# A change to a kernel

A Trainium2 kernel in raw Bass. Each change is traced through the code before it is run; then its result is given, and at the end why.

## The kernel

This version passes the check below. Parts that the changes do not touch are left out, as marked.

~~~python
from contextlib import ExitStack
import concourse.bass as bass
from concourse import mybir
ALU = mybir.AluOpType
ACT = mybir.ActivationFunctionType
F32 = mybir.dt.float32
BF16 = mybir.dt.bfloat16
F32R = mybir.dt.float32r
AX_X = mybir.AxisListType.X
P = 128
H = 16
DH = P // H
N = 256
TB = N // P
# ... lines 15 to 30 left out
BIG = 1e15
# ... lines 32 to 35 left out
ROWS = 32
def after(engine, semaphore, count):
    if isinstance(count, int) and count <= 0:
        return
    engine.wait_ge(semaphore, count)
# ... lines 41 to 44 left out
class Names:
    def __init__(self, nc, stack):
        self.nc, self.stack = nc, stack
    def sb(self, name, shape, dt=F32):
        return self.stack.enter_context(self.nc.sbuf_tensor(name, shape, dt))
    def ps(self, name, shape, dt=F32):
        return self.stack.enter_context(self.nc.psum_tensor(name, shape, dt))
    def sem(self, name):
        return self.stack.enter_context(self.nc.semaphore(name))
def load_and_fold(nc, io, keep, tiles):
    with ExitStack() as stack:
# ... lines 56 to 78 left out
        def transposes(sources, dst, parts=P):
# ... lines 80 to 108 left out
        with nc.Block() as block:
            @block.sync
            def _(sp):
                sp.dma_start(keep.ident, io["consts"][:, C_IDENT:C_IDENT + P]).then_inc(consts_in, 16)
# ... lines 113 to 141 left out
                for dst, src in loads:
                    sp.dma_start(dst, src).then_inc(weights_in, 16)
# ... lines 144 to 171 left out
            def _(dve):
# ... lines 173 to 177 left out
                for n, (parts, cols, items, dst) in enumerate(jobs):
                    i = n % 4
                    dve.wait_ge(bank_full[i], count_at[i][n])
                    src = bank[i][0:parts, 0:cols]
                    scale = float(P) ** -0.5
                    if isinstance(dst, tuple):
                        hi, lo = dst
                        src = src.rearrange("p (a b) -> p a b", a=hi.shape[1])
# ... lines 186 to 188 left out
                        ins = nc.vector.scalar_tensor_tensor(out=lo, in0=src, scalar=scale, in1=hi, op0=ALU.mult,
                                                             op1=ALU.subtract)
                    else:
                        if len(dst.shape) == 3:
                            src = src.rearrange("p (a b) -> p a b", a=dst.shape[1])
                        if n < H // 4:
                            src, dst = src[:, :, 0:P - 1], dst[:, :, 0:P - 1]
                        ins = nc.vector.tensor_copy(dst, src)
                    ins.then_inc(bank_read[i], 1)
# ... lines 198 to 202 left out
            def _(act):
# ... lines 204 to 206 left out
                for n, (parts, cols, items, dst) in enumerate(jobs):
                    if isinstance(dst, tuple):
                        act.wait_ge(bank_full[n % 4], count_at[n % 4][n])
                        src = bank[n % 4][0:parts, 0:cols].rearrange("p (a b) -> p a b", a=dst[0].shape[1])
# ... lines 211 to 230 left out
def causal_attention(nc, keep, batches):
    pairs = batches // 2
    PT = 2 * TB
    W2 = 2 * N
    GH = 4
    GROUPS = H // GH
# ... lines 237 to 240 left out
    BACK_AT, ATTN_AT, PROJECT_AT = 5, 10, 12
    NORM_AT, XTURN_AT, VALUES_AT = 10, 14, 16
    with ExitStack() as stack:
# ... lines 244 to 263 left out
        o_ps = m.ps("o_ps0", [P, 512])
        misc = m.ps("misc0", [P, 512])
# ... lines 266 to 268 left out
        v_ready, v_done = m.sem("v_ready"), m.sem("v_done")
        g_ready, g_taken, g_rounded, g_split = m.sem("g_ready"), m.sem("g_taken"), m.sem("g_rounded"), m.sem("g_split")
        s_ready, max_done, exp_done = m.sem("s_ready"), m.sem("max_done"), m.sem("exp_done")
        p_turned, pT_done, pv_done = m.sem("p_turned"), m.sem("pT_done"), m.sem("pv_done")
        o_copied, o_turned, rec_done, attn_done = m.sem("o_copied"), m.sem("o_turned"), m.sem("rec_done"), m.sem("attn_done")
# ... lines 274 to 285 left out
        def pe_turn_x(pe, p):
            pe.wait_ge(xh_done, (p + 1) * PT)
            after(pe, res_done, p - 1)
            for t in range(PT):
                last = nc.tensor.transpose(misc[:, t * P:(t + 1) * P], xh[:, t, :], keep.ident)
            last.then_inc(xh_turned, 1)
# ... lines 292 to 331 left out
        def pe_values(pe, p, s, i):
            u, kind = divmod(s, 3)
            g, a = divmod(u, 2)
            pe.wait_ge(pT_done, p * SLOTS + s + 1)
            if a == 0 and kind == 1:
                after(pe, o_copied, p * GROUPS + g)
                if g == 0:
                    pe.wait_ge(v_done, p + 1)
            for q in (2 * kind - 2, 2 * kind - 1):
                out = o_ps[q * ROWS:(q + 1) * ROWS, a * N:(a + 1) * N]
                h = g * GH + q
                nc.tensor.matmul(out, v[:, i, a * TB, h, :], pT[:, u % 2, q, 0:2, :], start=True, stop=False,
                                 skip_group_check=True)
                last = nc.tensor.matmul(out[:, P:N], v[:, i, a * TB + 1, h, :], pT[:, u % 2, q, 2, :], start=False,
                                        stop=True, skip_group_check=True)
            last.then_inc(pv_done, 1)
        def pe_turn_back(pe, p, t, makes):
            pe.wait_ge(o_copied, (p + 1) * GROUPS)
            pe.wait_ge(v_done, makes)
# ... lines 351 to 354 left out
            last.then_inc(o_turned, 1)
# ... lines 356 to 366 left out
        def act_xT(act, p):
            act.wait_ge(xh_turned, p + 1)
            after(act, v_ready, p)
            after(act, x_split, p)
            nc.scalar.copy(xTs[:, :], misc[:, :]).then_inc(xTs_done, 1)
        def act_values(act, p, i):
            act.wait_ge(v_ready, p + 1)
            after(act, pv_done, (p - 1) * 2 * UNITS)
            nc.scalar.copy(v[:, i, :, :, 0:DH], misc[:, :].rearrange("p (t h e) -> p t h e", t=PT, h=H)
                           ).then_inc(v_done, 1)
        def act_fold(act, p, h):
            act.wait_ge(g_ready, p * H + h + 1)
            after(act, g_split, p * H + h - 1)
            nc.scalar.copy(g_all[:, h % 2, :], g_ps[:, :]).then_inc(g_taken, 1)
        def act_exp(act, p, s):
# ... lines 382 to 384 left out
            for q in range(4 if kind == 0 else 2):
                at = slice(q, q + 1) if kind == 0 else slice(2 * q, 2 * q + 2)
# ... lines 387 to 390 left out
        def act_attnT(act, p):
            act.wait_ge(attn_turned, p + 1)
            after(act, proj_ready, p)
            nc.scalar.copy(attnT[:, :], misc[:, :]).then_inc(attnT_done, 1)
# ... lines 395 to 418 left out
        def dve_norm(dve, p):
            after(dve, xh_turned, p)
            for t in range(PT):
                n = p * PT + t
                nc.vector.tensor_scalar(xh[:, t, 0:P - 1], keep.x[:, n, 0:P - 1], keep.mv[:, n, 0:1], keep.rstd_col(n),
                                        ALU.subtract, ALU.mult).then_inc(xh_done, 1)
# ... lines 425 to 431 left out
        def dve_turned(dve, p, s):
# ... lines 433 to 435 left out
            dst = pT[:, u % 2, :, 0, :] if kind == 0 else pT[:, u % 2, heads_of(s), 1:3, :]
            src = t_ps[s % 2][:, :]
            src = src.rearrange("p (h n) -> p h n", h=GH) if kind == 0 else src.rearrange("p (h c n) -> p h c n", h=2, c=2)
            nc.vector.tensor_copy(dst, src).then_inc(pT_done, 1)
        def dve_copy_o(dve, p, g):
            dve.wait_ge(pv_done, (p * GROUPS + g + 1) * 4)
            after(dve, o_turned, p * PT)
            nc.vector.tensor_copy(o[:, :, g, :], o_ps[:, :].rearrange("p (a n) -> p a n", a=2)).then_inc(o_copied, 1)
        def dve_normalise(dve, p, t):
            dve.wait_ge(o_turned, p * PT + t + 1)
            by_head = misc[:, :].rearrange("p (h r) -> p h r", h=H)
            nc.vector.reciprocal(rec[:, t, :], by_head[:, :, DH]).then_inc(rec_done, 1)
# ... lines 448 to 473 left out
        END = pairs - 1
        with nc.Block() as block:
# ... lines 476 to 515 left out
            def _(act):
# ... lines 517 to 520 left out
                def body(p, i, first, last):
                    for s in range(SLOTS):
# ... lines 523 to 526 left out
                        if not first and s == ATTN_AT:
                            act_attnT(act, p - 1)
                        if not last:
                            if s == XTURN_AT:
                                act_xT(act, p + 1)
                            if s == VALUES_AT:
                                act_values(act, p + 1, 1 - i)
                over_turns(act, body)
                act_attnT(act, END)
            @block.gpsimd
            def _(pool):
                nc.gpsimd.memset(xh[:, :, P - 1:P], 1.0).then_inc(set_up, 1)
                nc.gpsimd.memset(ones[:, :], 1.0).then_inc(cleared, 1)
                nc.gpsimd.memset(v[:, :, :, :, DH:ROWS], 0.0).then_inc(cleared, 1)
                pool.wait_ge(cleared, 2)
                nc.gpsimd.memset(v[:, :, :, :, DH:VW], 1.0).then_inc(set_up, 2)
# ... lines 543 to 558 left out
            def _(dve):
                dve_norm(dve, 0)
                def body(p, i, first, last):
                    for s in range(SLOTS):
# ... lines 563 to 566 left out
                        if lagged % 6 == 5 and (lagged >= 0 or not first):
                            done = at_lag(p, s, VALUE_LAG)
                            dve_copy_o(dve, done[0], done[1] // 6)
                        if not first:
                            if BACK_AT <= s < BACK_AT + PT:
                                dve_normalise(dve, p - 1, s - BACK_AT)
                            if s == PROJECT_AT:
                                dve_residual(dve, p - 1)
                            if s == PROJECT_AT + 1:
# ... lines 576 to 579 left out
                for s in range(SLOTS - TURN_LAG, SLOTS):
                    dve_turned(dve, END, s)
                dve_copy_o(dve, END, GROUPS - 1)
                for t in range(PT):
                    dve_normalise(dve, END, t)
                dve_residual(dve, END)
                dve_stats(dve, END)
def over_pairs(engine, pairs, body):
# ... lines 588 to 590 left out
    if pairs > 2:
        with engine.Fori(2, pairs) as p:
            body(p, False)
def route(nc, keep, wide, tiles):
    pairs = tiles // (2 * TC)
    with ExitStack() as stack:
# ... lines 597 to 611 left out
        x_ps = [m.ps(f"x_ps{i}", [P, 512]) for i in range(2)]
        l_ps = [m.ps(f"l_ps{i}", [P, 512]) for i in range(2)]
# ... lines 614 to 617 left out
        with nc.Block() as block:
            @block.tensor
            def _(pe):
                def body(p, first):
                    for i in range(2):
# ... lines 623 to 627 left out
                        for t in range(TC):
                            last = nc.tensor.transpose(x_ps[i][:, t * P:(t + 1) * P], xh[:, i, t, :], keep.ident)
# ... lines 630 to 639 left out
            def _(act):
                def body(p, first):
                    for i in range(2):
# ... lines 643 to 646 left out
                        nc.scalar.copy(xTs[:, i, :], x_ps[i][:, :]).then_inc(xTs_done, 1)
                        act.wait_ge(xTs_done, c + 1)
                        nc.scalar.copy(wide.xT[:, c, :], xTs[:, i, :]).then_inc(xT_done, 1)
# ... lines 650 to 653 left out
            def _(dve):
                def norm(c, i):
                    for t in range(TC):
                        n = c * TC + t
                        nc.vector.tensor_scalar(xh[:, i, t, :], keep.x[:, n, :], keep.mv[:, n, 0:1],
                                                keep.rstd_col(n), ALU.subtract, ALU.mult).then_inc(xh_done, 1)
# ... lines 660 to 673 left out
                def then(ins):
                    steps[0] += 1
                    ins.then_inc(step, 1)
# ... lines 677 to 679 left out
                bias = keep.biases[:, R_EB:R_EB + E].unsqueeze(1).to_broadcast([P, tiles, E])
# ... lines 681 to 694 left out
                def ranks(values, rank, test, width):
                    for e in range(width):
                        ins = v.memset(rank[:, :, e:e + 1], float(width - 1 - e))
                    then(ins)
                    for d in range(1, width):
                        lo, hi = slice(0, width - d), slice(d, width)
# ... lines 701 to 706 left out
                then(v.tensor_tensor(grouped, grouped,
                                     gtest[:, :, :].rearrange("p t g -> p (t g)").unsqueeze(2)
                                     .to_broadcast([P, tiles * NG, EG]), ALU.mult))
                ranks(choice, rank, test, E)
                then(v.scalar_tensor_tensor(out=test[:, :, :], in0=rank[:, :, :], scalar=float(TOP_K),
                                            in1=score[:, :, :], op0=ALU.is_lt, op1=ALU.mult))
# ... lines 713 to 715 left out
                then(v.scalar_tensor_tensor(out=rank[:, :, :], in0=test[:, :, :], scalar=SCALING,
                                            in1=inv[:, :].unsqueeze(2).to_broadcast([P, tiles, E]),
                                            op0=ALU.mult, op1=ALU.mult))
# ... lines 719 to 725 left out
def experts(nc, keep, wide, tiles):
    pairs = tiles // (2 * TC)
    chunks = 2 * pairs
    with ExitStack() as stack:
# ... lines 730 to 737 left out
        g_ps = [m.ps(f"eg_ps{i}", [P, 512]) for i in range(2)]
        u_ps = [m.ps(f"eu_ps{i}", [P, 512]) for i in range(2)]
        w_ps = [m.ps(f"ew_ps{i}", [P, 512]) for i in range(2)]
        wT_ps = m.ps("wT_ps", [P, 1024], BF16)
        y_ps = m.ps("y_ps", [P, 512])
# ... lines 743 to 747 left out
        with nc.Block() as block:
            @block.tensor
            def _(pe):
# ... lines 751 to 758 left out
                def down(n, j, q, c, first):
# ... lines 760 to 762 left out
                    for t in range(TC):
                        last = nc.tensor.matmul(y_ps[:, t * P:(t + 1) * P], inter[:, q, t * P:(t + 1) * P],
                                                keep.downT[:, j, :], start=(j == 0 and t == 0),
                                                stop=(j == BLOCKS - 1), skip_group_check=True)
# ... lines 767 to 802 left out
            def _(act):
                def copy_weights(c, i):
                    act.wait_ge(w_turned, c + 1)
                    after(act, w_ready, (c - 1) * PAIRS)
                    nc.scalar.copy(wT[:, i, :], wT_ps[0:PARTS * E, 0:CHUNK]).then_inc(wT_done, 1)
# ... lines 808 to 822 left out
            def _(dve):
# ... lines 824 to 840 left out
                def body(p, first):
                    for i in range(2):
                        c = 2 * p + i
                        for j in range(BLOCKS):
# ... lines 845 to 859 left out
                            if j < PAIRS:
                                nc.vector.tensor_tensor(gated[:, q, :], u_ps[q][:, :], act_g[:, q, :],
                                                        ALU.mult).then_inc(gated_done, 1)
                                dve.wait_ge(gated_done, c * PAIRS + j + 1)
                                dve.wait_ge(w_ready, c * PAIRS + j + 1)
                                nc.vector.tensor_tensor(inter[:, q, :], w_ps[q][:, :], gated[:, q, :],
                                                        ALU.mult).then_inc(inter_done, 1)
                            else:
                                nc.vector.tensor_tensor(inter[:, q, :], u_ps[q][:, :], act_g[:, q, :],
                                                        ALU.mult).then_inc(inter_done, 1)
# ... lines 870 to 876 left out
                statistics(chunks - 1)
def hyperbolic_attention(nc, keep, batches):
    GROUP = 4
    GROUPS = H // GROUP
    HP = H // 2
    PITCH = 64
    DROWS = 3 * DH + 4
    IROW, IROWS = 32, 6
# ... lines 885 to 894 stand in the diff
        xTs = m.sb("xTs3", [P, N])
        vst = m.sb("vst", [P, TB, P])
        sq = m.sb("sq", [P, TB, 2 * P])
        norm2 = m.sb("norm2", [P, TB, 2, H])
        gap = m.sb("gap", [P, TB, 2, H])
        sides = m.sb("sides", [P, 2, TB, 2, H])
        signs = m.sb("signs", [P, 2, TB, 2, H])
        inverse = m.sb("inverse", [P, 2, TB, 2, H])
        far = m.sb("far", [P, 2, TB, H])
        rows = m.sb("rows", [P, 2, TB, H, PITCH], F32R)
        rowsT = m.sb("rowsT", [P, HP, 2, N], F32R)
        u = m.sb("u", [P, 2, HP, 2 * W2])
        spare = m.sb("spare", [P, SPARE, 2 * W2])
        v = m.sb("v3", [P, 2, TB, H, ROWS])
        o = m.sb("o3", [P, GROUPS, N])
# ... lines 910 to 919 stand in the diff
        xh_done, xh_turned, xT_done, qkv_ready = S_("xh_done3"), S_("xh_turned3"), S_("xT_done3"), S_("qkv_ready")
        hi_done, qkv_taken = S_("hi_done"), S_("qkv_taken")
        norm2_done, split_done, gap_done = S_("norm2_done"), S_("split_done"), S_("gap_done")
# ... lines 923 to 929 stand in the diff
        def spare_user(b, p):
            return (b, p - SPARE) if p >= SPARE else (b - 1, p + SPARE if p + SPARE < HP else p)
        def next_pair(b, p, one_after):
            if p + 1 < HP:
                return b, p + 1
            return (b + 1, 0) if one_after else None
        def pe_turn_x(pe, b):
            pe.wait_ge(xh_done, (b + 1) * TB)
            after(pe, res_done, b - 3)
            after(pe, hi_done, b * TB)
            after(pe, qkv_taken, b * TB)
            for j in range(TB):
                last = nc.tensor.transpose(misc[:, j * P:(j + 1) * P], xh[:, j, :], keep.ident)
            last.then_inc(xh_turned, 1)
        def pe_qkv(pe, b, j):
            pe.wait_ge(xT_done, b + 1)
            after(pe, hi_done, b * TB + j)
            after(pe, qkv_taken, b * TB + j)
            nc.tensor.matmul(misc[:, 0:3 * P], xTs[:, j * P:(j + 1) * P], keep.qkvoT[:, 0:3, :], start=True,
                             stop=True).then_inc(qkv_ready, 1)
# ... lines 950 to 989 stand in the diff
            pe.wait_ge(hi_done, users * TB)
            pe.wait_ge(qkv_taken, users * TB)
            after(pe, attn_done, b * TB + j)
            for g in range(GROUPS):
                last = nc.tensor.transpose(misc[:, g * P:(g + 1) * P], o[:, g, j * P:(j + 1) * P], keep.ident)
            last.then_inc(o_turned, 1)
        def pe_turn_attn(pe, b):
            pe.wait_ge(attn_done, (b + 1) * TB)
            for j in range(TB):
                last = nc.tensor.transpose(misc[:, j * P:(j + 1) * P], attn[:, j, :], keep.ident)
            last.then_inc(attn_turned, 1)
        def pe_project(pe, b):
            pe.wait_ge(attnT_done, b + 1)
            for j in range(TB):
                last = nc.tensor.matmul(misc[:, N + j * P:N + (j + 1) * P], attnT[:, j * P:(j + 1) * P],
                                        keep.qkvoT[:, 3, :], start=True, stop=True)
            last.then_inc(proj_ready, 1)
        def act_xT(act, b):
            act.wait_ge(xh_turned, b + 1)
            after(act, qkv_ready, b * TB)
            nc.scalar.copy(xTs[:, :], misc[:, 0:N]).then_inc(xT_done, 1)
        def act_hi(act, b, j):
            act.wait_ge(qkv_ready, b * TB + j + 1)
            after(act, rows_turned, b * HP)
            after(act, norm2_done, b)
            by_head = lambda n: misc[:, n * P:(n + 1) * P].rearrange("p (h e) -> p h e", h=H)
            twice = lambda n: by_head(n).unsqueeze(2).to_broadcast([P, H, 2, DH])
            first = rows[:, 0, j, :, 0:2 * DH].rearrange("p h (n e) -> p h n e", n=2)
            apart = rows[:, 1, j, :, 0:4 * DH].rearrange("p h (n e) -> p h n e", n=2)[:, :, :, 0:DH]
            nc.scalar.activation(first, twice(0), ACT.Copy, scale=-4.0)
            nc.scalar.activation(apart, twice(1), ACT.Copy)
# ... lines 1021 to 1029 stand in the diff
            if p in PRODUCTS:
                act.wait_ge(prod_done, b * len(PRODUCTS) + PRODUCTS.index(p) + 1)
                last = nc.scalar.activation(extra, extra, ACT.Sqrt)
            else:
                act.wait_ge(u_done, b * HP + p + 1)
                before = spare_user(b, p)
                after(act, sum_done, before[0] * HP + before[1] + 1)
                nc.scalar.activation(extra, pair, ACT.Sqrt, bias=1.0, scale=0.5)
                last = nc.scalar.activation(pair, pair, ACT.Sqrt, scale=0.5)
            last.then_inc(root_done, 1)
        def act_weights(act, b, p, i):
            pair = u[:, i, p, :]
            whole = p in PRODUCTS
            act.wait_ge(sum_done, b * HP + p + 1)
            nc.scalar.activation(pair, pair, ACT.Ln, bias=1.0 if whole else 0.0).then_inc(ln_done, 1)
            act.wait_ge(ln_done, b * HP + p + 1)
            nc.scalar.activation(pair, pair, ACT.Exp, scale=-1.0 if whole else -2.0).then_inc(w_done, 1)
        def act_attnT(act, b):
            act.wait_ge(attn_turned, b + 1)
            after(act, proj_ready, b)
            nc.scalar.copy(attnT[:, :], misc[:, 0:N]).then_inc(attnT_done, 1)
# ... lines 1051 to 1056 stand in the diff
                t = b * TB + j
                nc.vector.tensor_scalar(xh[:, j, :], keep.x[:, t, :], keep.mv[:, t, 0:1], keep.rstd_col(t),
                                        ALU.subtract, ALU.mult).then_inc(xh_done, 1)
        def dve_lo(dve, b, j):
            vec = nc.vector
            dve.wait_ge(hi_done, b * TB + j + 1)
            after(dve, v_done, b)
            by_head = lambda n: misc[:, n * P:(n + 1) * P].rearrange("p (h e) -> p h e", h=H)
            vec.scalar_tensor_tensor(out=rows[:, 0, j, :, 2 * DH:3 * DH], in0=by_head(0), scalar=-4.0,
                                     in1=rows[:, 0, j, :, 0:DH], op0=ALU.mult, op1=ALU.subtract)
            vec.tensor_tensor(rows[:, 1, j, :, DH:2 * DH], by_head(1), rows[:, 1, j, :, 0:DH], ALU.subtract)
            vec.tensor_copy(vst[:, j, :], misc[:, 2 * P:3 * P]).then_inc(qkv_taken, 1)
        def dve_features(dve, b):
            vec = nc.vector
            vec.tensor_reduce(norm2[:, :, :, :].rearrange("p j s h -> p (j s h)"),
                              sq[:, :, :].rearrange("p j (g e) -> p (j g) e", e=DH), AX_X, ALU.add).then_inc(norm2_done, 1)
            dve.wait_ge(norm2_done, b + 1)
            vec.tensor_scalar(gap[:, :, :, :], norm2[:, :, :, :], -1.0, 1.0, ALU.mult, ALU.add).then_inc(gap_done, 1)
            vec.tensor_scalar(rows[:, 0, :, :, NORM_Q], norm2[:, :, 0, :], 2.0, None, ALU.mult)
            vec.tensor_scalar(rows[:, 1, :, :, NORM_K], norm2[:, :, 1, :], 2.0, None, ALU.mult).then_inc(split_done, 1)
            dve.wait_ge(gap_done, b + 1)
            vec.tensor_scalar(sides[:, 0], gap[:, :, :, :], TINY, None, ALU.max)
            vec.tensor_scalar(sides[:, 1], gap[:, :, :, :], -1.0, TINY, ALU.mult, ALU.max).then_inc(sides_done, 1)
# ... lines 1080 to 1082 left out
            for side, at in ((0, NORM_Q), (1, NORM_K)):
                vec.scalar_tensor_tensor(out=rows[:, side, :, :, at + 1], in0=norm2[:, :, side, :], scalar=2.0,
                                         in1=rows[:, side, :, :, at], op0=ALU.mult, op1=ALU.subtract)
            dve.wait_ge(sides_done, 2 * (b + 1))
            vec.reciprocal(inverse[:, :, :, :, :], sides[:, :, :, :, :]).then_inc(inverse_done, 1)
        def dve_features_end(dve, b):
            vec = nc.vector
            dve.wait_ge(inverse_done, b + 1)
            vec.tensor_tensor(inverse[:, :, :, :, :], inverse[:, :, :, :, :], signs[:, :, :, :, :], ALU.mult
                              ).then_inc(masked_done, 1)
            dve.wait_ge(masked_done, b + 1)
            for a in range(2):
                ins = vec.scalar_tensor_tensor(out=far[:, a, :, :], in0=signs[:, 1 - a, :, 1, :], scalar=BIG,
                                               in1=inverse[:, a, :, 1, :], op0=ALU.mult, op1=ALU.add)
            ins.then_inc(far_done, 1)
            at = lambda side, n: rows[:, side, :, :, IROW + n:IROW + n + 4:3]
            near = inverse[:, :, :, 0, :].rearrange("p a t h -> p t h a")
            there = far[:, :, :, :].rearrange("p a t h -> p t h a")
            vec.tensor_copy(at(0, 0), near)
            vec.tensor_copy(at(0, 1), near)
            dve.wait_ge(far_done, b + 1)
            vec.tensor_copy(at(1, 0), there)
            vec.tensor_copy(at(1, 2), there).then_inc(inv_hi_done, 1)
# ... lines 1106 to 1123 stand in the diff
        def dve_product(dve, b, p, i):
            dve.wait_ge(u_done, b * HP + p + 1)
            before = spare_user(b, p)
# ... lines 1127 to 1138 stand in the diff
            nc.vector.reciprocal(rec[:, j, :], ov[:, :, DH]).then_inc(rec_done, 1)
            dve.wait_ge(rec_done, b * TB + j + 1)
            after(dve, attn_turned, b)
            nc.vector.tensor_tensor(attn[:, j, :].rearrange("p (h e) -> p h e", h=H), ov[:, :, 0:DH],
                                    rec[:, j, :].unsqueeze(2).to_broadcast([P, H, DH]), ALU.mult
                                    ).then_inc(attn_done, 1)
        def dve_residual(dve, b):
            dve.wait_ge(proj_ready, b + 1)
            xs = keep.x[:, bass.ds(b * TB, TB), :]
            nc.vector.tensor_tensor(xs, misc[:, N:2 * N].rearrange("p (t d) -> p t d", t=TB), xs, ALU.add
# ... lines 1149 to 1153 left out
        def over_batches(engine, body):
            turns = batches // 2
# ... lines 1156 to 1160 left out
            if turns > 2:
                turn(1, False, False)
            if turns > 3:
                with engine.Fori(2, turns - 1) as r:
                    turn(r, False, False)
            if turns > 1:
                turn(turns - 1, False, True)
        END = batches - 1
# ... lines 1169 to 1199 stand in the diff
                            if p == ATTN_AT:
# ... lines 1201 to 1208 stand in the diff
                    for j in range(TB):
                        pe_turn_o(pe, b, j, batches)
# ... lines 1211 to 1222 stand in the diff
                for p in range(HP):
                    if p not in ROWS_BY_VECTOR:
                        copy_rows(act, 0, p)
# ... lines 1226 to 1246 stand in the diff
                act_attnT(act, END - 1)
                for p in range(HP):
                    act_weights(act, END, p, 1)
                act_attnT(act, END)
            @block.gpsimd
# ... lines 1252 to 1269 stand in the diff
                dve_features_end(dve, 0)
                dve_norm(dve, 1)
                for p in ROWS_BY_VECTOR:
                    copy_rows(dve, 0, p)
                dve_distances(dve, 0, 0, 0)
# ... lines 1275 to 1310 stand in the diff
                    dve_stats(dve, b)
def mlp(nc, io, keep, y_dram, tiles):
    pairs = tiles // (2 * TC)
    chunks = 2 * pairs
    with ExitStack() as stack:
        m = Names(nc, stack)
        xh = m.sb("xh4", [P, 2, TC, P])
        xTs = m.sb("xTs4", [P, 2, CHUNK])
# ... lines 1319 to 1322 left out
        x_ps = m.ps("x_ps4", [P, 512])
        h_ps = [m.ps(f"h_ps{i}", [P, 512]) for i in range(4)]
        y_ps = [m.ps(f"y_ps4{i}", [P, 512]) for i in range(2)]
# ... lines 1326 to 1330 left out
        with nc.Block() as block:
            @block.tensor
            def _(pe):
                def turn(c, i):
                    pe.wait_ge(xh_done, (c + 1) * TC)
                    after(pe, xT_done, c)
                    for t in range(TC):
                        last = nc.tensor.transpose(x_ps[:, t * P:(t + 1) * P], xh[:, i, t, :], keep.ident)
# ... lines 1339 to 1346 left out
                def down(c, i):
                    after(pe, y_done, c - 1)
                    for w in range(WB):
                        pe.wait_ge(relu_done, c * WB + w + 1)
                        for t in range(TC):
                            last = nc.tensor.matmul(y_ps[i][:, t * P:(t + 1) * P], hidden[:, i, w, t * P:(t + 1) * P],
                                                    w2[:, w, :], start=(w == 0 and t == 0),
                                                    stop=(w == WB - 1), skip_group_check=True)
# ... lines 1355 to 1366 left out
            def _(act):
                def body(p, first):
                    for i in range(2):
# ... lines 1370 to 1373 left out
                        nc.scalar.copy(xTs[:, i, :], x_ps[:, :]).then_inc(xT_done, 1)
# ... lines 1375 to 1382 left out
            def _(dve):
                b2 = keep.biases[:, R_B2:R_B2 + P].unsqueeze(1).to_broadcast([P, TC, P])
                def norm(c, i):
                    after(dve, xh_turned, c - 1)
                    for t in range(TC):
                        n = c * TC + t
                        nc.vector.tensor_scalar(xh[:, i, t, :], keep.x[:, n, :], keep.mv[:, n, 0:1],
                                                keep.rstd_col(n), ALU.subtract, ALU.mult).then_inc(xh_done, 1)
# ... lines 1391 to 1421 left out
class Kept:
    def __init__(self, m, tiles):
# ... lines 1424 to 1427 left out
        self.ident_f = m.sb("ident", [P, P])
        self.ident = self.ident_f[:, :]
# ... lines 1430 to 1450 left out
def two_blocks(nc, io, out, batches, stop=9):
    tiles = batches * TB
    with ExitStack() as stack:
        keep = Kept(Names(nc, stack), tiles)
        with ExitStack() as first:
# ... lines 1456 to 1458 left out
            if stop >= 1:
                causal_attention(nc, keep, batches)
# ... lines 1461 to 1465 left out
        if stop >= 3:
            rstd_of_all(nc, keep, tiles, "hyp")
            hyperbolic_attention(nc, keep, batches)
# ... lines 1469 to 1512 left out
~~~

## The check

Each version is built for the chip and then run in the instruction-level simulator with its race detector on. The run must end, and the outputs must be finite and agree with the reference within bounds. A version can fail by a data race, a semaphore race, a deadlock, NaN or inf, wrong values, a read of memory that it has not written, or a refusal by the build. The simulator fills memory that was never written with NaN and refuses most reads of bytes that still belong to an earlier tile. The race detector takes semaphore waits and drains, with what follows from them, as order. Queue order serves between TensorE's matmuls and transposes, except in the row-tile case below; on another engine it does not order a compute instruction's write after an earlier compute instruction's read, whatever the distance. It also counts as data races, when nothing orders them, two engines on one PSUM bank and 32-partition quadrant, reads included; two matmuls from different row tiles of one tiling mode into one bank and quadrant; and two Pool instructions in which different Q7 cores both read or both write the same 16 partitions, the cores being counted from each operand's start partition. A wait on an engine's compute instruction covers its earlier compute instructions. Most reads of SBUF or PSUM bytes last written under another tensor's name are refused, padding included.

## Change 1, to the kernel above

~~~diff
--- before.py
+++ after.py
@@ -885,10 +885,11 @@
     NORM_Q, NORM_K = 3 * DH, 3 * DH + 2
     W2 = 2 * N
     SPARE = 6
-    PRODUCTS = (2, 3, 4, 5)
-    ROWS_BY_VECTOR = (1, 4, 7)
+    PRODUCTS = (0, 1, 4, 6)
+    ROWS_BY_VECTOR = (3, 5)
     TURN_ROWS_AT = 4
-    BACK_AT, ATTN_AT, PROJECT_AT = 3, 5, 6
+    VALUES_AT = (2, 3, 5, 6)
+    BACK_AT, ATTN_AT, PROJECT_AT = 4, 6, 7
     with ExitStack() as stack:
         m = Names(nc, stack)
         xh = m.sb("xh3", [P, TB, P])
@@ -910,10 +911,11 @@
         rec = m.sb("rec3", [P, TB, H])
         attn = m.sb("attn3", [P, TB, P])
         attnT = m.sb("attnT3", [P, N])
+        one = m.sb("one3", [P, 1])
         d_ps = m.ps("d_ps", [P, 2 * W2])
         i_ps = m.ps("i_ps", [P, 2 * W2])
-        o_ps = [m.ps(f"o_ps3{n}", [P, 512]) for n in range(2)]
-        r_ps = m.ps("r_ps", [P, 512])
+        o_ps = m.ps("o_ps3", [P, 512])
+        r_ps = [m.ps(f"r_ps{n}", [P, 512]) for n in range(2)]
         misc = m.ps("misc3", [P, 512])
         S_ = m.sem
         zeroed, v_cleared = S_("zeroed"), S_("v_cleared")
@@ -923,7 +925,7 @@
         sides_done, inverse_done, masked_done, far_done = S_("sides_done"), S_("inverse_done"), S_("masked_done"), S_("far_done")
         inv_hi_done, rows_done, rows_turned, rowsT_done = S_("inv_hi_done"), S_("rows_done"), S_("rows_turned"), S_("rowsT_done")
         v_done = S_("v_done3")
-        d_ready, dist_done, i_ready, u_done = S_("d_ready"), S_("dist_done"), S_("i_ready"), S_("u_done")
+        pair_ready, dist_done, u_done = S_("pair_ready"), S_("dist_done"), S_("u_done")
         prod_done, root_done, sum_done, ln_done, w_done, pv_done = S_("prod_done"), S_("root_done"), S_("sum_done3"), S_("ln_done"), S_("w_done"), S_("pv_done3")
         o_copied, o_turned, rec_done, attn_done = S_("o_copied3"), S_("o_turned3"), S_("rec_done3"), S_("attn_done3")
         attn_turned, attnT_done, proj_ready, res_done = S_("attn_turned3"), S_("attnT_done3"), S_("proj_ready3"), S_("res_done3")
@@ -950,40 +952,37 @@
         def pe_turn_rows(pe, b, p):
             if p == 0:
                 pe.wait_ge(rows_done, b + 1)
-            after(pe, rowsT_done, b * HP + p)
+            after(pe, rowsT_done, b * HP + p - 1)
             for side in range(2):
                 for j in range(TB):
                     at = (side * TB + j) * P
                     src = rows[:, side, j, 2 * p:2 * p + 2, :].rearrange("p h f -> p (h f)").bitcast(F32)
-                    last = nc.tensor.transpose(r_ps[:, at:at + P], src, keep.ident)
+                    last = nc.tensor.transpose(r_ps[p % 2][:, at:at + P], src, keep.ident)
             last.then_inc(rows_turned, 1)
-        def pe_pairwise(p, r0, n, ps):
-            for e in range(2):
-                at = slice(e * PITCH + r0, e * PITCH + r0 + n)
-                for j in range(TB):
-                    last = nc.tensor.matmul(ps[:, e * W2 + j * N:e * W2 + (j + 1) * N],
-                                            rowsT[at, p, 1, j * P:(j + 1) * P], rowsT[at, p, 0, :],
-                                            start=True, stop=True)
-            return last
-        def pe_distances(pe, b, p):
+        def pe_pairs(pe, b, p):
             pe.wait_ge(rowsT_done, b * HP + p + 1)
             after(pe, dist_done, b * HP + p)
-            pe_pairwise(p, 0, DROWS, d_ps).then_inc(d_ready, 1)
-        def pe_inverses(pe, b, p):
             after(pe, u_done, b * HP + p)
-            pe_pairwise(p, IROW, IROWS, i_ps).then_inc(i_ready, 1)
-        def pe_values(pe, b, p, i):
-            pe.wait_ge(w_done, b * HP + p + 1)
-            if p == 0:
+            for j in range(TB):
+                for ps, r0, n in ((d_ps, 0, DROWS), (i_ps, IROW, IROWS)):
+                    for e in range(2):
+                        at = slice(e * PITCH + r0, e * PITCH + r0 + n)
+                        last = nc.tensor.matmul(ps[:, e * W2 + j * N:e * W2 + (j + 1) * N],
+                                                rowsT[at, p, 1, j * P:(j + 1) * P], rowsT[at, p, 0, :],
+                                                start=True, stop=True)
+            last.then_inc(pair_ready, 1)
+        def pe_values(pe, b, g, i):
+            pe.wait_ge(w_done, b * HP + 2 * g + 2)
+            if g == 0:
                 pe.wait_ge(v_done, b + 1)
-                after(pe, o_copied, b * 2)
-            g = p // 2
-            for e in range(2):
-                q = p % 2 * 2 + e
-                out = o_ps[g // 2][q * ROWS:(q + 1) * ROWS, (g % 2) * N:(g % 2 + 1) * N]
-                for j in range(TB):
-                    last = nc.tensor.matmul(out, v[:, i, j, 2 * p + e, :], u[:, i, p, e * W2 + j * N:e * W2 + (j + 1) * N],
-                                            start=(j == 0), stop=(j == TB - 1))
+            if g % 2 == 0:
+                after(pe, o_copied, b * 2 + g // 2)
+            for j in range(TB):
+                for q in range(GROUP):
+                    out = o_ps[q * ROWS:(q + 1) * ROWS, (g % 2) * N:(g % 2 + 1) * N]
+                    at = q % 2 * W2 + j * N
+                    last = nc.tensor.matmul(out, v[:, i, j, g * GROUP + q, :], u[:, i, 2 * g + q // 2, at:at + N],
+                                            start=(j == 0), stop=(j == TB - 1), skip_group_check=True)
             last.then_inc(pv_done, 1)
         def pe_turn_o(pe, b, j, users):
             pe.wait_ge(o_copied, (b + 1) * 2)
@@ -1021,9 +1020,10 @@
             nc.scalar.activation(sq[:, j, :], misc[:, 0:2 * P], ACT.Square).then_inc(hi_done, 1)
         def copy_rows(engine, b, p):
             engine.wait_ge(rows_turned, b * HP + p + 1)
-            after(engine, i_ready, (b - 1) * HP + p + 1)
+            after(engine, pair_ready, (b - 1) * HP + p + 1)
             dst = rowsT[:, p, :, :].rearrange("p s n -> p (s n)")
-            ins = nc.scalar.copy(dst, r_ps[:, :]) if engine is nc.scalar else nc.vector.tensor_copy(dst, r_ps[:, :])
+            src = r_ps[p % 2][:, :]
+            ins = nc.scalar.copy(dst, src) if engine is nc.scalar else nc.vector.tensor_copy(dst, src)
             ins.then_inc(rowsT_done, 1)
         def act_roots(act, b, p, i):
             pair, extra = u[:, i, p, :], spare[:, p % SPARE, :]
@@ -1051,6 +1051,13 @@
         def pool_sum(pool, b, p, i):
             pool.wait_ge(root_done, b * HP + p + 1)
             nc.gpsimd.tensor_tensor(u[:, i, p, :], u[:, i, p, :], spare[:, p % SPARE, :], ALU.add).then_inc(sum_done, 1)
+        def pool_values(pool, b, i):
+            pool.wait_ge(qkv_taken, (b + 1) * TB)
+            after(pool, pv_done, (b - 1) * GROUPS)
+            for j in range(TB):
+                ins = nc.gpsimd.tensor_tensor(v[:, i, j, :, 0:DH], vst[:, j, :].rearrange("p (h e) -> p h e", h=H),
+                                              one[:, :].unsqueeze(2).to_broadcast([P, H, DH]), ALU.mult)
+            ins.then_inc(v_done, 1)
         def dve_norm(dve, b):
             after(dve, xh_turned, b)
             for j in range(TB):
@@ -1106,18 +1113,11 @@
             dve.wait_ge(inv_hi_done, b + 1)
             vec.tensor_tensor(at(0, 2), near, at(0, 0), ALU.subtract)
             vec.tensor_tensor(at(1, 1), there, at(1, 0), ALU.subtract).then_inc(rows_done, 1)
-        def dve_values(dve, b, i):
-            dve.wait_ge(qkv_taken, (b + 1) * TB)
-            after(dve, pv_done, (b - 1) * HP)
-            for j in range(TB):
-                ins = nc.vector.tensor_copy(v[:, i, j, :, 0:DH], vst[:, j, :].rearrange("p (h e) -> p h e", h=H))
-            ins.then_inc(v_done, 1)
         def dve_distances(dve, b, p, i):
-            dve.wait_ge(d_ready, b * HP + p + 1)
-            after(dve, pv_done, (b - 2) * HP + p + 1)
+            dve.wait_ge(pair_ready, b * HP + p + 1)
+            after(dve, pv_done, (b - 2) * GROUPS + p // 2 + 1)
             nc.vector.tensor_scalar(u[:, i, p, :], d_ps[:, :], 0.0, None, ALU.max).then_inc(dist_done, 1)
         def dve_ratio(dve, b, p, i):
-            dve.wait_ge(i_ready, b * HP + p + 1)
             dve.wait_ge(dist_done, b * HP + p + 1)
             nc.vector.scalar_tensor_tensor(out=u[:, i, p, :], in0=i_ps[:, :], scalar=1.0 / DEN_MIN,
                                            in1=u[:, i, p, :], op0=ALU.min, op1=ALU.mult).then_inc(u_done, 1)
@@ -1127,12 +1127,11 @@
             after(dve, sum_done, before[0] * HP + before[1] + 1)
             nc.vector.scalar_tensor_tensor(out=spare[:, p % SPARE, :], in0=u[:, i, p, :], scalar=2.0,
                                            in1=u[:, i, p, :], op0=ALU.add, op1=ALU.mult).then_inc(prod_done, 1)
-        def dve_copy_o(dve, b):
-            dve.wait_ge(pv_done, (b + 1) * HP)
+        def dve_copy_o(dve, b, n):
+            dve.wait_ge(pv_done, b * GROUPS + 2 * n + 2)
             after(dve, o_turned, b * TB)
-            for n in range(2):
-                nc.vector.tensor_copy(o[:, 2 * n:2 * n + 2, :], o_ps[n][:, :].rearrange("p (g n) -> p g n", g=2)
-                                      ).then_inc(o_copied, 1)
+            nc.vector.tensor_copy(o[:, 2 * n:2 * n + 2, :], o_ps[:, :].rearrange("p (g n) -> p g n", g=2)
+                                  ).then_inc(o_copied, 1)
         def dve_normalise(dve, b, j):
             dve.wait_ge(o_turned, b * TB + j + 1)
             ov = misc[:, :].rearrange("p (h r) -> p h r", h=H)
@@ -1169,31 +1168,28 @@
         with nc.Block() as block:
             @block.tensor
             def _(pe):
-                pe.wait_ge(zeroed, 4)
+                pe.wait_ge(zeroed, 5)
                 pe_turn_x(pe, 0)
                 for j in range(TB):
                     pe_qkv(pe, 0, j)
                 for p in range(HP):
                     pe_turn_rows(pe, 0, p)
-                pe_distances(pe, 0, 0)
-                pe_inverses(pe, 0, 0)
+                pe_pairs(pe, 0, 0)
                 def body(b, i, one_before, two_before, one_after, two_after):
                     for p in range(HP):
+                        if one_after and p == 0:
+                            pe_turn_x(pe, b + 1)
                         following = next_pair(b, p, one_after)
                         if following:
-                            pe_distances(pe, *following)
-                        if one_before and p > 0:
-                            pe_values(pe, b - 1, p - 1, 1 - i)
-                        if following:
-                            pe_inverses(pe, *following)
+                            pe_pairs(pe, *following)
+                        if one_before and p in VALUES_AT:
+                            pe_values(pe, b - 1, VALUES_AT.index(p), 1 - i)
                         if one_after:
+                            if p in (1, 2):
+                                pe_qkv(pe, b + 1, p - 1)
                             if p >= TURN_ROWS_AT:
                                 for r in (2 * (p - TURN_ROWS_AT), 2 * (p - TURN_ROWS_AT) + 1):
                                     pe_turn_rows(pe, b + 1, r)
-                            if p == 0:
-                                pe_turn_x(pe, b + 1)
-                            if p in (1, 2):
-                                pe_qkv(pe, b + 1, p - 1)
                         if two_before:
                             if BACK_AT <= p < BACK_AT + TB:
                                 pe_turn_o(pe, b - 2, p - BACK_AT, b + 2 if one_after else batches)
@@ -1201,8 +1197,6 @@
                                 pe_turn_attn(pe, b - 2)
                             if p == PROJECT_AT:
                                 pe_project(pe, b - 2)
-                    if one_before:
-                        pe_values(pe, b - 1, HP - 1, 1 - i)
                 over_batches(pe, body)
                 def finish(b):
                     after(pe, res_done, b)
@@ -1211,12 +1205,12 @@
                     pe_turn_attn(pe, b)
                     pe_project(pe, b)
                 finish(END - 1)
-                for p in range(HP):
-                    pe_values(pe, END, p, 1)
+                for g in range(GROUPS):
+                    pe_values(pe, END, g, 1)
                 finish(END)
             @block.scalar
             def _(act):
-                act.wait_ge(zeroed, 4)
+                act.wait_ge(zeroed, 5)
                 act_xT(act, 0)
                 for j in range(TB):
                     act_hi(act, 0, j)
@@ -1226,21 +1220,22 @@
                 def body(b, i, one_before, two_before, one_after, two_after):
                     if one_before:
                         nc.scalar.preload_act_table_set("natural_log_exp_and_others")
-                    if one_after:
-                        act_xT(act, b + 1)
                     for p in range(HP):
                         if one_before:
                             act_weights(act, b - 1, p, 1 - i)
                         if one_after:
-                            if p < TB:
-                                act_hi(act, b + 1, p)
-                            if p >= 6:
-                                copy_rows(act, b + 1, (0, 2)[p - 6])
+                            if p == 0:
+                                act_xT(act, b + 1)
+                            if p in (2, 3):
+                                act_hi(act, b + 1, p - 2)
+                            if p == HP - 1:
+                                copy_rows(act, b + 1, 0)
                     for p in range(HP):
                         act_roots(act, b, p, i)
-                        if one_after and p in (0, 2, 3):
-                            copy_rows(act, b + 1, {0: 3, 2: 5, 3: 6}[p])
-                        if two_before and p == 1:
+                        if one_after:
+                            for r in {0: (1,), 1: (2,), 3: (4,), 5: (6,), 6: (7,)}.get(p, ()):
+                                copy_rows(act, b + 1, r)
+                        if two_before and p == 4:
                             act_attnT(act, b - 2)
                 over_batches(act, body)
                 nc.scalar.preload_act_table_set("natural_log_exp_and_others")
@@ -1252,18 +1247,21 @@
             def _(pool):
                 nc.gpsimd.memset(rows[:, :, :, :, :].bitcast(F32), 0.0).then_inc(v_cleared, 1)
                 nc.gpsimd.memset(v[:, :, :, :, DH:ROWS], 0.0).then_inc(v_cleared, 1)
+                nc.gpsimd.memset(one[:, :], 1.0).then_inc(zeroed, 1)
                 pool.wait_ge(v_cleared, 2)
                 nc.gpsimd.memset(rows[:, 0, :, :, NORM_K:NORM_K + 2].bitcast(F32), 1.0).then_inc(zeroed, 1)
                 nc.gpsimd.memset(rows[:, 1, :, :, NORM_Q:NORM_Q + 2].bitcast(F32), 1.0).then_inc(zeroed, 1)
                 nc.gpsimd.memset(v[:, :, :, :, DH:VW], 1.0).then_inc(zeroed, 2)
+                pool.wait_ge(zeroed, 5)
                 def body(b, i, one_before, two_before, one_after, two_after):
+                    pool_values(pool, b, i)
                     for p in range(HP):
                         pool_sum(pool, b, p, i)
                 over_batches(pool, body)
             @block.vector
             def _(dve):
                 dve_norm(dve, 0)
-                dve.wait_ge(zeroed, 4)
+                dve.wait_ge(zeroed, 5)
                 for j in range(TB):
                     dve_lo(dve, 0, j)
                 dve_features(dve, 0)
@@ -1275,36 +1273,38 @@
                 def body(b, i, one_before, two_before, one_after, two_after):
                     for p in range(HP):
                         dve_ratio(dve, b, p, i)
-                        following = next_pair(b, p, one_after)
-                        if following:
-                            dve_distances(dve, *following, i if p + 1 < HP else 1 - i)
-                        if p == 0:
-                            dve_values(dve, b, i)
-                            if two_before:
-                                dve_copy_o(dve, b - 2)
                         if p in PRODUCTS:
                             dve_product(dve, b, p, i)
                         if one_after:
-                            if p in (1, 2):
-                                dve_lo(dve, b + 1, p - 1)
-                            if p == 2:
+                            if p in (2, 3):
+                                dve_lo(dve, b + 1, p - 2)
+                            if p == 3:
                                 dve_features(dve, b + 1)
-                            if p == 3:
                                 dve_features_end(dve, b + 1)
                             for r in ROWS_BY_VECTOR:
                                 if p == TURN_ROWS_AT + r // 2:
                                     copy_rows(dve, b + 1, r)
+                        if one_before:
+                            if p == VALUES_AT[1] + 1:
+                                dve_copy_o(dve, b - 1, 0)
+                            if p == VALUES_AT[3] + 1:
+                                dve_copy_o(dve, b - 1, 1)
                         if two_before:
                             if BACK_AT <= p < BACK_AT + TB:
                                 dve_normalise(dve, b - 2, p - BACK_AT)
-                            if p == PROJECT_AT + 1:
+                            if p == PROJECT_AT:
                                 dve_residual(dve, b - 2)
                                 dve_stats(dve, b - 2)
                         if two_after and p == 5:
                             dve_norm(dve, b + 2)
+                        following = next_pair(b, p, one_after)
+                        if following:
+                            dve_distances(dve, *following, i if p + 1 < HP else 1 - i)
                 over_batches(dve, body)
                 for b in (END - 1, END):
-                    dve_copy_o(dve, b)
+                    if b == END:
+                        for n in range(2):
+                            dve_copy_o(dve, b, n)
                     for j in range(TB):
                         dve_normalise(dve, b, j)
                     dve_residual(dve, b)
~~~

### Trace

1. Hunks in order.
- Constants: PRODUCTS (0,1,4,6), ROWS_BY_VECTOR (3,5), new VALUES_AT (2,3,5,6), BACK_AT/ATTN_AT/PROJECT_AT 4/6/7.
- New SBUF `one` [P,1]; `o_ps` becomes one tile, `r_ps` two.
- Semaphores `d_ready`, `i_ready` replaced by `pair_ready`.
- `pe_turn_rows` alternates `r_ps[p % 2]`, with its wait loosened by one; `pe_pairs` merges distances and inverses; `pe_values` goes by group.
- `copy_rows` reads `r_ps[p % 2]` and waits on `pair_ready`.
- `pool_values` replaces `dve_values`; `dve_distances` gets new waits and `dve_ratio` loses its wait on `i_ready`; `dve_copy_o` is split by n.
- Block bodies: the PE, ACT, Pool and DVE orders are rearranged; `zeroed` goes from 4 to 5.

2. PSUM space. `d_ps` and `i_ps` are [P,1024] fp32, 2 banks each; `o_ps` 1, `r_ps` 2, `misc` 1. The total is 8 banks, which is what the chip has. `one` is a few bytes per partition. Space closes.

3. `pe_pairs`: can two row tiles meet in a bank? Head e writes columns e*512 onward, so e=0 is bank 0 and e=1 bank 1 of each tile; each bank receives one row tile only (rows e*64.. for `d_ps`, e*64+32.. for `i_ps`). Every matmul is start and stop on its own columns, so cleared bits harm nothing. The waits `dist_done` and `u_done` at b*HP+p cover the previous readers of both tiles. `dve_ratio` lost `i_ready`, but its `dist_done` wait follows `dist_done`'s instruction, which waited `pair_ready`. Closed.

4. `pe_values`: j is now the outer loop, so four groups are open in one bank. Output q covers partitions 32q to 32q+31. The Trainium skill's PSUM page states that on trn2 `first_mm` clears one bank over the quadrants written, so q=1's start leaves quadrant 0's bits alone. For odd g the starts clear bits of even g's columns, already finished. Values closes. Weights for pairs 2g and 2g+1 are covered by `w_done` >= b*HP+2g+2, incremented by ACT alone in order.

5. Pool. `zeroed` receives 1 (`one`), 1, 1 and 2: five. All readers wait for 5, Pool included, before `pool_values` reads `one` under its own name. `one` as [P,1,1] broadcasts to [P,H,DH]; all operands are SBUF. Slot i of `v` was last read by batch b-2, and `pv_done` >= (b-1)*4 covers batches 0..b-2. `dve_lo` waits `v_done` >= b before overwriting `vst`. Closed.

6. `r_ps` double buffering. The wait is `after(pe, rowsT_done, b * HP + p - 1)`. Turn p overwrites the bank last read by copy p-2, so the intended meaning is "copies 0..p-2 are done", p-1 of them in this batch. Do only those increments reach that count? The increments come from `copy_rows` on two engines: in batch 0 ACT runs `if p not in ROWS_BY_VECTOR`, so 0,1,2,4,6,7, and DVE runs 3,5.
- Turn 0 and 1: counts -1 and 0, no wait. Turn 2: count 1; copies 0 and 1 are both ACT, in order.
- Turn 3: count 2, met by ACT copies 0 and 1.
- After turn 3, copies 2 and 3 are both outstanding. Copy 2 (ACT) waits `rows_turned` >= 3; copy 3 (DVE) waits `rows_turned` >= 4. The other wait, on `pair_ready` at (b-1)*HP+p+1, is nonpositive in batch 0 and returns.
- Turn 4: count 3. Increments present: 0, 1, then either 2 from ACT or 3 from DVE.

7. Is copy 3 held behind copy 2 some other way? Turn 3 needs only count 2, so it does not wait for copy 2. DVE before copy 3 runs `dve_features_end(dve, 0)` and `dve_norm(dve, 1)`; the printed lines of those wait on features and `xh_turned`, none on copy 2. The engines are independent streams. So {0,1,3} also yields 3, and turn 4 may then write `r_ps[0]` while copy 2 is still reading it. With one bank and the older count b*HP+p, every earlier copy had to finish before the next turn, so alternating engines was harmless; that protection went with the loosened wait. The wait can be met by different increments, on the very first batch.

8. The same pattern returns at turn 5 (count 4, met by 3 or 4), turn 6 (copies 4 and 5) and turn 7 (5 or 6), and again in later batches.

9. Schedule of `o_ps` in a batch with both predecessors, b=2. PE at p=4 issues `pe_turn_o(0,0)`; at p=5 it first runs `pe_values(1, 2)`, with `after(pe, o_copied, b * 2 + g // 2)` = 3, then `pe_turn_o(0,1)`. Batch 0 gives two `o_copied`; the third is `dve_copy_o(1,0)` at DVE p=4. That waits `o_turned` >= 1*TB = 2, but only one turn has been issued, and the second stands behind `pe_values` on PE. DVE's `dve_normalise(0,0)`, which `pe_turn_o(0,1)` needs through `attn_done`, also stands behind that copy. Both engines would wait for ever, whenever a batch index reaches 2. The batch count of the check is not printed.

10. Weighing. Two faults stand: the ambiguous `rowsT_done` wait in the prologue of batch 0, and the circular wait in batch 2. The first is met far earlier and depends neither on the batch count nor on timing, since no printed wait orders copy 2 against copy 3. The overwritten read of `r_ps[0]` is its consequence. Forecast: the detector reports a semaphore race on `rowsT_done` in the row transposes of batch 0, with the deadlock behind it.

Verdict before the run: it fails with a semaphore race (chance of passing: 3 in 100).

### Result

The version failed with a semaphore race.

~~~text
SemaphoreRace: DVE (I-12465) increments semaphore 196:rowsT_done from 3 to 4 and is not ordered after PE (I-9646)'s wait for it >= 3, which can be met by Activation (I-11360) (incremented it to 3) and also by this update: on hardware the wait may pass after either.
~~~

## Trying a fix

Steps 6 and 7 found it: PE's wait for 3 is turn 4's; ACT's copy 2 supplied the third increment, and DVE's copy 3 moves 3 to 4 unordered. Copies need one chain. Step 9's circular wait, also real, needs both turns back issued before PE slot 5.

~~~diff
--- before.py
+++ after.py
@@ -890,5 +890,5 @@
     TURN_ROWS_AT = 4
     VALUES_AT = (2, 3, 5, 6)
-    BACK_AT, ATTN_AT, PROJECT_AT = 4, 6, 7
+    BACK_AT, ATTN_AT, PROJECT_AT = 3, 6, 7
     with ExitStack() as stack:
         m = Names(nc, stack)
@@ -1021,4 +1021,5 @@
         def copy_rows(engine, b, p):
             engine.wait_ge(rows_turned, b * HP + p + 1)
+            after(engine, rowsT_done, b * HP + p)
             after(engine, pair_ready, (b - 1) * HP + p + 1)
             dst = rowsT[:, p, :, :].rearrange("p s n -> p (s n)")
~~~

Each copy now follows its predecessor, so every count of `rowsT_done` names fixed copies, and two row banks stay in use. With BACK_AT 3, turns back fall at PE slots 3 and 4; `dve_normalise` of j=0 runs at DVE slot 3, before `dve_copy_o` at slot 4. The turn at slot 3 waits for `dve_lo` of slot 3, issued earlier on DVE. Further cross-engine cycles or an unrelated hidden race remain the risk; none shows in the printed orders. Chance of passing: 77 in 100.

The patched version passed the check.

The pass confirms that chaining the copies removes the race. The patched version was not run on a chip, and no run tested the `BACK_AT` hunk alone, so the deadlock rests on the code. With each turn's wait loosened by one, the one count over both engines relies on the chain, but the banks do not: copies p-1 and p use different ones. The patch thus adds more order than needed and gives up their overlap on ACT and DVE. Counting even and odd copies separately would keep it: each turn would then wait for the previous copy of its own bank, and `pe_pairs` for the count of its pair's parity.

## Why change 1 failed

The rule is the message's: a count must not be reachable through an increment of work other than the work it stands for. An increment that the wait did not count is safe when it is ordered after the wait, or after the increments that the wait counted; copy 3's was ordered after neither. The old `b * HP + p` kept one copy outstanding at a time.

The second fault's rule: an engine must not wait for something that needs an instruction queued behind that wait. Before the change `dve_copy_o` ran a batch later, at slot 0, with two `o_ps` tiles. The turns back that it waited for were those of the batch before, queued on PE in the previous body, and the only values that waited for `o_copied` were those of p = 0, so no such wait stood between the two turns back.

A chip can be harmed: turn 4 may write `r_ps[0]` while ACT still reads it for copy 2. The Trainium skill's PSUM page says that such an overlap in one bank and quadrant raises `PSUM_COLLISION` and gives wrong reads. Whether timing hits it is not run.

The trace in hindsight. Steps 6 and 7 decided it: the count at turn 4 is reachable as copies {0,1,2} or {0,1,3}. Step 8 asserted "again in later batches" without tracing it. The printed lines agree for copies 2 and 3, since ACT makes copy 2 after `act_roots` of pair 1 and DVE makes copy 3 at slot 5 with no wait on it, but no run shows this separately. For turns 5 and 7 of later batches the step is too wide. On PE they follow `pe_pairs` of slots 6 and 7, whose `u_done` waits need `dve_ratio` of DVE slots 6 and 7, and DVE issues those after copies 3 and 5. There turns 4 and 6 are the exposed ones: copy 3 or 5 is already counted, so the count can be met without copy 2 or 4.

Step 9's circular wait stands in the code of the failing version and was never reached by a run. The patched version lacks it: both turns back are queued on PE at slots 3 and 4, ahead of `pe_values` for group 2 at slot 5.

To carry over. When a buffer is doubled and the wait before its reuse is loosened by one, list which engines increment that semaphore. If two engines' increments can then be outstanding together, check whether the count can be met without the one increment that frees the slot.
